# A change to a kernel

A Trainium2 kernel in raw Bass. Each change is traced through the code before it is run; then its result is given, and at the end why.

## The inputs

From the reference program:

~~~python
kernel_name = 'mk_recurrent_d1_jaxref_r4_19575c'
_drawn_inputs = setup_inputs
def setup_inputs(seed: int=0):
    np.random.seed(seed)
    _w = jnp.asarray
    def _L0_attn_setup():
        import jax, jax.numpy as jnp
        import numpy as np
        def soft_clamp(x, lo, hi, sharpness):
            c = (hi + lo) / 2.0
            r = (hi - lo) / 2.0
            xn = (x - c) / (r + 1e-08)
            return jnp.tanh(xn * sharpness) / sharpness * r + c
        key = jax.random.key(seed)
        ks = jax.random.split(key, 7)
        B, L, D, N = (2, 512, 256, 16)
        x = jax.random.normal(ks[0], (B, L, D), dtype=jnp.float32)
        Wdt = jax.random.normal(ks[1], (D, D), dtype=jnp.float32) * 0.02
        bdt = jnp.full((D,), -2.0, dtype=jnp.float32)
        WB = jax.random.normal(ks[2], (N, D), dtype=jnp.float32) * (1.0 / np.sqrt(D))
        WC = jax.random.normal(ks[3], (N, D), dtype=jnp.float32) * (1.0 / np.sqrt(D))
        A_log = jax.random.normal(ks[4], (D, N), dtype=jnp.float32) * 0.1
        Dp = jnp.full((D,), 0.1, dtype=jnp.float32)
        return {'x': x, 'Wdt': Wdt, 'bdt': bdt, 'WB': WB, 'WC': WC, 'A_log': A_log, 'Dp': Dp}
    _L0_attn_in = _L0_attn_setup()
    def _L0_ffn_setup():
        import jax, jax.numpy as jnp
        import numpy as np
        import math
        N_EXP = 8
        TOP_K = 2
        CAPACITY_FACTOR = 1.25
        def _capacity(num_tokens):
            cap = math.floor(TOP_K * CAPACITY_FACTOR * num_tokens / N_EXP)
            cap += cap % 2
            return int(cap)
        key = jax.random.key(seed)
        k1, k2, k3, k4 = jax.random.split(key, 4)
        B, C, d = (4, 256, 256)
        x = jax.random.normal(k1, (B, C, d), dtype=jnp.float32)
        w_g = jax.random.normal(k2, (d, N_EXP), dtype=jnp.float32) * 0.02
        c_fc = jax.random.normal(k3, (N_EXP, d, 4 * d), dtype=jnp.float32) * 0.02
        c_proj = jax.random.normal(k4, (N_EXP, 4 * d, d), dtype=jnp.float32) * 0.02
        return {'x': x, 'w_g': w_g, 'c_fc': c_fc, 'c_proj': c_proj}
    _L0_ffn_in = _L0_ffn_setup()
    _d = {'L0_attn_x': _L0_attn_in['x'], 'L0_attn_Wdt': _L0_attn_in['Wdt'], 'L0_attn_bdt': _L0_attn_in['bdt'], 'L0_attn_WB': _L0_attn_in['WB'], 'L0_attn_WC': _L0_attn_in['WC'], 'L0_attn_A_log': _L0_attn_in['A_log'], 'L0_attn_Dp': _L0_attn_in['Dp'], 'L0_ffn_w_g': _L0_ffn_in['w_g'], 'L0_ffn_c_fc': _L0_ffn_in['c_fc'], 'L0_ffn_c_proj': _L0_ffn_in['c_proj']}
    _x0 = _d['L0_attn_x']
    _d['L0_attn_x'] = jax.random.normal(jax.random.fold_in(jax.random.key(seed), 1), (4, 1024, 256), dtype=_x0.dtype)
    del _x0
    return _d
def setup_inputs(seed=0):
    import zlib
    import numpy as np
    out = dict(_drawn_inputs(seed))
    spreads = {'L0_attn_bdt': (-2.0, 0.6), 'L0_attn_Dp': (0.10000000149011612, 0.6)}
    factors = {'L0_attn_Wdt': 8.0, 'L0_attn_A_log': 8.0}
    for name, (base, spread) in spreads.items():
        noise = np.random.default_rng([zlib.crc32(name.encode()), seed]).standard_normal(out[name].shape)
        drawn = base * np.exp(spread * noise) if base else spread * noise
        out[name] = jnp.asarray(drawn.astype(out[name].dtype))
    for name, factor in factors.items():
        out[name] = (out[name] * factor).astype(out[name].dtype)
    return out
~~~

## The kernel

This version passes the check below. Parts that the changes do not touch are left out, as marked.

~~~python
from contextlib import ExitStack
import concourse.bass as bass
from concourse import mybir
NB, NT, D, NS = 4, 1024, 256, 16
NE, CAP, FF = 8, 1280, 1024
P = 128
DH = D // P
TOK = NB * NT
TILES = TOK // P
CH = NT // P
HALF = 64
NHALF = NT // HALF
BLK = 16
NBLK = NT // BLK
BPB = P // BLK
QUAD = 4
QPB = BLK // QUAD
RING = 2 * BLK
# ... lines 19 to 27 stand in the diff
DT_LO, DT_HI, SHARP = 0.001, 0.1, 0.5
DT_C, DT_R = (DT_HI + DT_LO) / 2, (DT_HI - DT_LO) / 2
# ... lines 30 to 36 stand in the diff
    ctx = ExitStack()
    with ctx:
        def sb(name, shape, dt=f32):
# ... lines 40 to 47 stand in the diff
        ident = sb("ident", [P, P])
        ones = sb("ones", [P, P])
        bsum = sb("bsum", [P, P])
        winmask = sb("winmask", [P, 8])
        zeros = sb("zeros", [P, 2 * D])
        neghalf = sb("neghalf", [P, NB])
        pick = sb("pick", [P, BLK, P])
        dtbias = sb("dtbias", [P, 1])
        a16 = sb("a16", [P, DH * NS])
        be = sb("be", [P, NT, 2])
        ccol = sb("ccol", [P, BLK + NT])
# ... lines 59 to 66 stand in the diff
        def take(n):
            at[0] += n
            assert at[0] <= ARENA, at[0]
            return arena[:, at[0] - n:at[0]]
        SD = NB * DH * HALF
        tanhb = take(2 * P * HALF).rearrange("p (f s t) -> p f s t", f=2, t=HALF)
        stage = take(2 * 2 * SD).rearrange("p (f w s) -> p f w s", f=2, w=2)
        da = take(RING * P).rearrange("p (t d) -> p t d", d=P)
        ur = take(RING * P).rearrange("p (t d) -> p t d", d=P)
        hr = take(RING * P).rearrange("p (t d) -> p t d", d=P)
        win = take(BLK * NG * WIN).rearrange("p (t c g) -> p t c g", g=NG, c=WIN)
        xt = take(DH * TS).rearrange("p (k s) -> p k s", k=DH)
# ... lines 79 to 86 stand in the diff
        vv = take(P)
        junk = take(2 * P).rearrange("p (f d) -> p f d", f=2)
# ... lines 89 to 96 left out
        at2 = [0]
        def lay(n):
            at2[0] += n
            assert at2[0] <= ARENA, at2[0]
            return arena[:, at2[0] - n:at2[0]]
        xnat = lay(TILES * D).rearrange("p (b i d) -> p b i d", b=NB, i=CH)
        xnT = lay(CH * DH * NB * P).rearrange("p (i k b t) -> p i k b t", i=CH, k=DH, b=NB)
        spl = lay(CH * DH * NB * P).rearrange("p (i k m) -> p i k m", i=CH, k=DH)
# ... lines 105 to 111 stand in the diff
        wdt_sb = lay(DH * D).rearrange("p (k m) -> p k m", k=DH)
        wb_sb = lay(DH * 32).rearrange("p (k m) -> p k m", k=DH)
        wc_sb = lay(DH * 32).rearrange("p (k m) -> p k m", k=DH)
        wg_sb = lay(DH * NE).rearrange("p (k m) -> p k m", k=DH)
# ... lines 116 to 119 left out
        JT = TILES
# ... lines 121 to 129 left out
        inc = lay(NE * 2 * JT).rearrange("p (e k j) -> p e k j", e=NE, k=2)
        keepm = lay(NE * 2 * JT).rearrange("p (e k j) -> p e k j", e=NE, k=2)
        lows = lay(P)
        top = lay(2 * JT).rearrange("p (k j) -> p k j", k=2)
# ... lines 134 to 145 stand in the diff
            assert at3[0] <= ARENA, at3[0]
            return arena[:, at3[0] - n:at3[0]]
        GR = 4
        xl = end(2 * GR * D).rearrange("p (f g d) -> p f g d", f=2, g=GR)
        yl = end(2 * GR * D).rearrange("p (f g d) -> p f g d", f=2, g=GR)
        g0 = end(2 * GR * D).rearrange("p (f g d) -> p f g d", f=2, g=GR)
        g1 = end(2 * GR * D).rearrange("p (f g d) -> p f g d", f=2, g=GR)
# ... lines 153 to 155 left out
        ps = [ctx.enter_context(nc.psum_tensor(f"ps{i}", [P, 512], f32)) for i in range(8)]
        ld_x = [sem(f"ld_x{k}") for k in range(CH)]
        ld_w = sem("ld_w")
        ld_v = sem("ld_v")
        memz = sem("memz")
        padz = sem("padz")
# ... lines 162 to 165 left out
        xn_ready = sem("xn_ready")
# ... lines 167 to 172 left out
        sp_ready = sem("sp_ready")
# ... lines 174 to 184 left out
        dxn_ready = sem("dxn_ready")
        dx_done = [sem(f"dx_done{k}") for k in range(2)]
        lg_ps = sem("lg_ps")
        rt_in = sem("rt_in")
# ... lines 189 to 191 left out
        gap_exp = sem("gap_exp")
        route_ready = sem("route_ready")
# ... lines 194 to 200 stand in the diff
        h_ready = sem("h_ready")
        q_ready = sem("q_ready")
# ... lines 203 to 206 left out
        ta_ps = sem("ta_ps")
# ... lines 208 to 211 left out
        tanh_done = sem("tanh_done")
        stage_in = sem("stage_in")
# ... lines 214 to 219 left out
        decay_ready = sem("decay_ready")
        y_out = sem("y_out")
        dx_in = sem("dx_in")
        xrow_in = sem("xrow_in")
        xt_tp = sem("xt_tp")
        xt_in = sem("xt_in")
        mm1_ps = sem("mm1_ps")
        gelu_done = sem("gelu_done")
# ... lines 228 to 233 stand in the diff
        fin_y = [sem(f"fin_y{k}") for k in range(2)]
        fin_g = [sem(f"fin_g{k}") for k in range(2)]
        f_half = sem("f_half")
        f_ready = sem("f_ready")
# ... lines 238 to 246 left out
        for i in range(TPE):
            work += [("up", i, j, 4) for j in range(FC // 2)] + [("turn", i, 0, 1)] + [("down", i, c, 8) for c in range(2)]
        total = sum(w[3] for w in work)
        by_quad, n = [[] for _ in range(P // QUAD)], 0
# ... lines 251 to 256 stand in the diff
            for i in range(CH):
                sp.dma_start(xnat[:, :, i, :], xn_tok[:, :, i, :]).then_inc(ld_x[i], 16)
            sp.dma_start(wdt_sb, wdtT.rearrange("(k p) m -> p k m", p=P)).then_inc(ld_w, 16)
            sp.dma_start(wb_sb, wb.rearrange("(k p) m -> p k m", p=P)).then_inc(ld_w, 16)
            sp.dma_start(wc_sb, wc.rearrange("(k p) m -> p k m", p=P)).then_inc(ld_w, 16)
            sp.dma_start(wg_sb, w_g.rearrange("(k p) m -> p k m", p=P)).then_inc(ld_w, 16)
# ... lines 263 to 274 stand in the diff
                sp.wait_ge(fst_ready, i + 1)
                for h in range(2):
                    sp.dma_start(feed[2 * i + h, :, 0, :].rearrange("p (g t) -> p g t", t=HALF),
                                 dtc[:, i % 2].rearrange("p (g h t) -> p h g t", h=2, t=HALF)[:, h]).then_inc(fst_done[i % 2], 16)
                sp.dma_start(feed[2 * i:2 * i + 2, :, 1, :].rearrange("h p s -> p h s"),
                             dxc[:, i % 2].rearrange("p (h s) -> p h s", h=2)).then_inc(fst_done[i % 2], 16)
            sp.dma_start(feed[NHALF, :, 0, :], dtc[:, 1, 0:SD]).then_inc(fst_done[0], 16)
            sp.dma_start(feed[NHALF, :, 1, :], dxc[:, 1, 0:SD]).then_inc(fst_done[0], 16)
            sp.wait_ge(fst_done[0], 48 * CH // 2 + 32)
            sp.wait_ge(fst_done[1], 48 * CH // 2)
# ... lines 285 to 317 stand in the diff
                        sp.wait_ge(tanh_done, m * 2 + f + 1)
# ... lines 319 to 329 stand in the diff
            sp.wait_ge(decay_ready, NHALF + 1)
            sp.wait_ge(ta_ps, NT // QUAD + 1)
            sp.wait_ge(y_out, 16 * (NBLK + 2) + 1)
            for i in range(CH):
                if i >= 2:
# ... lines 335 to 340 stand in the diff
            sp.wait_ge(o_ready, CH)
# ... lines 342 to 349 stand in the diff
            n = [0]
            def made(ins):
                n[0] += 1
                ins.then_inc(consts, 1)
            g.memset(zeros[:, :], 0.0).then_inc(memz, 1)
# ... lines 355 to 359 left out
            made(g.memset(neghalf[:, :], -0.5))
            made(g.memset(dtbias[:, :], -DT_C * SHARP / (DT_R + 1e-8)))
            made(g.memset(lows, 1.0))
# ... lines 363 to 369 stand in the diff
            pk = pick[:, :, :].rearrange("p t (g n) -> p t g n", g=NG)
            made(g.affine_select(out=pk, in_=pk, compare_op=ALU.not_equal, fill=1.0, base=0,
                                 pattern=[[-NG, BLK], [-1, NG], [0, NS]], channel_multiplier=1))
            q4 = bsum[:, :].rearrange("p (b c) -> p b c", b=NB)
            made(g.affine_select(out=q4, in_=q4, compare_op=ALU.is_ge, fill=0.0, base=0,
                                 pattern=[[-32, NB], [0, 32]], channel_multiplier=1))
            made(g.affine_select(out=winmask[:, :], in_=winmask[:, :], compare_op=ALU.is_ge, fill=0.0, base=0,
                                 pattern=[[-NS, NG]], channel_multiplier=1))
            made(g.affine_select(out=lows, in_=lows, compare_op=ALU.is_gt, fill=0.0, base=0,
                                 pattern=[[1, P]], channel_multiplier=-1))
            made(g.memset(keepm[:, :, 0, 0:1], 0.0))
            pool.wait_ge(consts, n[0])
            made(g.affine_select(out=q4, in_=q4, compare_op=ALU.is_ge, fill=0.0, base=31,
                                 pattern=[[32, NB], [0, 32]], channel_multiplier=-1))
            made(g.affine_select(out=winmask[:, :], in_=winmask[:, :], compare_op=ALU.is_ge, fill=0.0, base=NS - 1,
                                 pattern=[[NS, NG]], channel_multiplier=-1))
            assert n[0] == CONSTS, n[0]
            rs = rstd[:, :].rearrange("p (b i) -> p b i", b=NB)
            for i in range(CH + 3):
                if i < CH:
                    pool.wait_ge(stat_ready, i + 1)
                    g.tensor_tensor(rs[:, :, i], vare[:, i, :], neghalf[:, :], ALU.pow).then_inc(rstd_ready, 1)
                if i >= 3:
# ... lines 393 to 414 stand in the diff
                pool.wait_ge(m_ready, count)
                g.tensor_tensor(sv[:, slot, 1:2], mx, neghalf[:, 0:1], ALU.pow).then_inc(s_ready, 1)
            def windows(half, ccols, count, blk):
                pool.wait_ge(s_ready, count)
                g.tensor_tensor(cs, ccols, sv[:, half * BLK:(half + 1) * BLK, 1], ALU.mult).then_inc(cs_ready, 1)
                pool.wait_ge(cs_ready, blk)
# ... lines 421 to 445 stand in the diff
            links = [0]
            def link(ins):
# ... lines 448 to 486 left out
            dve.wait_ge(consts, CONSTS)
            dve.wait_ge(a_exp, 1)
            v.tensor_scalar(a16[:, :], alog, -1.0 / 16.0, None, ALU.mult).then_inc(a_ready, 1)
            hops = [0]
            def hop(ins):
                hops[0] += 1
                ins.then_inc(rt_chain, 1)
# ... lines 494 to 500 stand in the diff
                hop(v.tensor_reduce(out=top[:, k, :], in_=cur.rearrange("p e j -> p j e"), axis=AX.X, op=ALU.max))
                hop(v.tensor_tensor(tmp, cur, top[:, k, :].unsqueeze(1).broadcast_to([P, NE, JT]), ALU.is_equal))
                hop(v.tensor_tensor(tmp, tmp, iom, ALU.mult))
# ... lines 504 to 516 left out
            hop(v.tensor_tensor_scan(inc.rearrange(kj), keepm.rearrange(kj), tot.rearrange(kj), 0.0, ALU.mult, ALU.add))
            hop(v.tensor_tensor(inc, inc, tot, ALU.subtract))
            hop(v.tensor_tensor(inc, inc, ps[7][:, :].rearrange("p (e k j) -> p e k j", e=NE, k=2), ALU.add))
# ... lines 520 to 534 stand in the diff
                v.tensor_copy(dsb, ps[5][:, P:2 * P]).then_inc(e_chain, 1)
                dve.wait_ge(e_chain, i + 1)
                v.scalar_tensor_tensor(be[:, cols, 1], ps[5][:, 0:P], 1.0 / CLAMP ** 2, dsb, ALU.mult, ALU.mult).then_inc(e_used, 1)
            dve.wait_ge(bc_sb, CH)
            for i in range(CH):
# ... lines 540 to 547 left out
                v.tensor_tensor(dxc[:, i % 2].rearrange("p (t b k) -> p k b t", b=NB, k=DH),
                                dtc[:, i % 2].rearrange("p (k b t) -> p k b t", k=DH, b=NB), xnT[:, i], ALU.mult).then_inc(fst_ready, 1)
# ... lines 550 to 556 stand in the diff
            dve.wait_ge(loop_go, 5)
            for s_, c_ in ((T_ready, BLK), (v_ready, BLK), (ac_ready, BLK), (m_ready, BLK), (h_ready, BLK), (q_ready, BLK)):
                dve.sem_inc(s_, c_)
# ... lines 560 to 595 left out
            def last_product(i):
# ... lines 597 to 600 left out
                v.tensor_tensor(sl[:, f], sl[:, f], yl[:, f], ALU.mult).then_inc(f_mul, 1)
                dve.wait_ge(f_mul, i + 1)
                if i >= 2:
                    dve.wait_ge(o_out[f], 16 * (i // 2))
# ... lines 605 to 611 stand in the diff
                    v.tensor_scalar(fm[:, f, b, :], g0[:, f, b, :], wsel[:, 0, b * CH + i:b * CH + i + 1], None,
                                    ALU.mult).then_inc(f_half, 1)
                for b in range(NB):
                    dve.wait_ge(f_half, NB * i + b + 1)
                    v.scalar_tensor_tensor(fm[:, f, b, :], g1[:, f, b, :], wsel[:, 1, b * CH + i:b * CH + i + 1],
                                           fm[:, f, b, :], ALU.mult, ALU.add).then_inc(f_ready, 1)
# ... lines 618 to 621 left out
        def _(act):
# ... lines 623 to 629 left out
            act.wait_ge(consts, CONSTS)
            a.activation(alog, alog, ACT.Tanh, scale=0.1).then_inc(a_tanh, 1)
# ... lines 632 to 637 stand in the diff
                    last = a.activation(xnT[:, i, k].rearrange("p b t -> p (b t)"), ps[TURN_BANKS[i % 2][k]][:, :], ACT.Copy)
                last.then_inc(xt_sb, 1)
            turned(0)
            for i in range(CH):
# ... lines 642 to 646 left out
                for k in range(DH):
                    a.activation(rel[:, i % 2, k, :], ps[2 + k][:, :], ACT.Relu, bias=bdt_sb[:, k:k + 1])
                    last = a.activation(spl[:, i, k, :], ps[2 + k][:, :], ACT.Abs, bias=bdt_sb[:, k:k + 1])
                last.then_inc(z_used, 1)
                act.wait_ge(z_used, i + 1)
                link(a.activation(spl[:, i], spl[:, i], ACT.Exp, scale=-1.0))
                a.activation(spl[:, i], spl[:, i], ACT.Ln, bias=1.0).then_inc(sp_half, 1)
# ... lines 654 to 659 stand in the diff
                if i + 2 < CH:
                    soft_clamp(i + 2)
                if i == 0:
# ... lines 663 to 672 stand in the diff
            act.sem_inc(da_done, 2)
# ... lines 674 to 702 stand in the diff
                a.activation(ysb, ps[3][:, 0:P], ACT.Copy).then_inc(y_sb, 1)
            with act.Fori(0, CH) as m:
                for g in range(BPB):
                    half, f = g % 2, g // 4
                    act.wait_ge(q_ready, m * P + (g * BLK + 1))
                    a.activation(ring_be[:, half * BLK:(half + 1) * BLK, :], be[:, bass.ds(m * P + g * BLK, BLK), :],
                                 ACT.Copy).then_inc(be_stage, 1)
                    for q in range(QPB):
# ... lines 711 to 724 left out
                        for kind, i, j, _ in by_quad[g * QPB + q]:
                            if kind == "up":
                                if j == 0:
                                    act.wait_ge(mm2_ps, m * (TPE * 2) + (i * 2 + 1))
                                act.wait_ge(mm1_ps, m * (TPE * FC // 2) + (i * FC // 2 + j + 2))
                                a.activation(hid[:, 2 * j:2 * j + 2, :].rearrange("p c s -> p (c s)"), ps[4 + j % 2][:, :],
                                             ACT.Gelu).then_inc(gelu_done, 1)
                            elif kind == "turn":
                                act.wait_ge(xt_tp, m * TPE + (i + 2))
# ... lines 734 to 740 stand in the diff
                        if g % 4 == 0 and q == 0:
                            act.wait_ge(stage_in, m * 32 + (16 * (f + 2)))
                            act.wait_ge(ta_ps, m * (P // QUAD) + (f * (HALF // QUAD) + 1))
                        last = tanh_ops(1 - f, 2 * (QPB * (g % 4) + q), 2)
                    if g % 4 == 3:
                        last.then_inc(tanh_done, 1)
                        act.wait_ge(tanh_done, m * 2 + (f + 2))
# ... lines 748 to 757 left out
        def _(pe):
# ... lines 759 to 770 left out
            for i in range(CH):
# ... lines 772 to 789 left out
                for b in range(NB):
                    j = b * CH + i
                    for k in range(DH):
                        last = t.matmul(ps[6][:, j * NE:(j + 1) * NE], xnT[:, i, k, b, :], wg_sb[:, k, :],
                                        start=k == 0, stop=k == DH - 1)
                if i == CH - 1:
                    last.then_inc(lg_ps, 1)
            pe.wait_ge(rt_in, 1)
# ... lines 798 to 803 stand in the diff
                    pe.wait_ge(e_used, i)
                for b in range(NB):
                    for k in range(DH):
                        t.matmul(ps[5][32 * b:32 * b + 32, 0:P], ones[:, 0:32], sq[:, k, b * P:(b + 1) * P],
# ... lines 808 to 813 stand in the diff
            pe.sem_inc(mm1_ps, 1)
            pe.sem_inc(mm2_ps, 1)
            pe.sem_inc(y_done, 1)
            pe.sem_inc(ta_ps, 1)
            def turn_rows(n):
                for k in range(DH):
# ... lines 820 to 832 stand in the diff
                pe.wait_ge(dx_in, (n + 1) * 16)
                t.matmul(ps[3][:, 0:P], ident[:, :], dxt, start=True, stop=False)
                for j in range(BLK):
                    last = t.matmul(ps[3][:, 0:P], win[:, j, BLK - 1 - j:2 * BLK - 1 - j, :].rearrange("p c g -> p (c g)"), hr[:, half * BLK + j, :],
                                    start=False, stop=j == BLK - 1)
                last.then_inc(y_done, 1)
            pe.wait_ge(h_ready, BLK + 1)
            with pe.Fori(0, CH) as m:
                for g in range(BPB):
# ... lines 842 to 845 left out
                    for q in range(QPB):
# ... lines 847 to 858 left out
                        for kind, i, j, _ in by_quad[g * QPB + q]:
                            if kind == "up":
                                if j == 0:
                                    if i == 0:
                                        pe.wait_ge(wf_in, m * 16 + 16)
                                    pe.wait_ge(xt_in, m * TPE + (i + 1))
                                pe.wait_ge(gelu_done, m * (TPE * FC // 2) + (i * FC // 2 + j + 1))
                                for c in range(2):
                                    for k in range(DH):
                                        last = t.matmul(ps[4 + j % 2][:, c * TS:(c + 1) * TS],
                                                        wf[:, k, (2 * j + c) * P:(2 * j + c + 1) * P], xt[:, k, :],
# ... lines 870 to 876 stand in the diff
                                    if i == 0:
                                        pe.wait_ge(wp_in, m * 16 + 16)
                                    pe.wait_ge(gelu_done, m * (TPE * FC // 2) + ((i + 1) * FC // 2 + 2))
                                    pe.wait_ge(ye_sb, m * TPE + (i + 1))
                                for k in range(FC):
                                    last = t.matmul(ps[7][:, j * D:(j + 1) * D], hid[:, k, j * P:(j + 1) * P], wp[:, k, :],
# ... lines 883 to 923 left out
~~~

## The check

Each version is built for the chip and then run in the instruction-level simulator with its race detector on. The run must end, and the outputs must be finite and agree with the reference within bounds. A version can fail by a data race, a semaphore race, a deadlock, NaN or inf, wrong values, a read of memory that it has not written, or a refusal by the build. The simulator fills memory that was never written with NaN and refuses most reads of bytes that still belong to an earlier tile.

## Change 1, to the kernel above

~~~diff
--- before.py
+++ after.py
@@ -19,9 +19,8 @@
 SLOTS = NE * CAP
 TS = 256
 TPE = CAP // TS
-PADROWS = 2 * TS
-TRASH = SLOTS + PADROWS
-XE_ROWS = TRASH + 2 * TOK
+SC = SLOTS // P
+EC = CAP // P
 YPAD = 2 * BLK
 FC = FF // P
 CLAMP = 20.0
@@ -30,7 +29,7 @@
 WIN = 2 * BLK - 1
 NG = NB * DH
 TURN_BANKS = ((0, 1), (5, 7))
-CONSTS = 20
+CONSTS = 22
 def build(nc, x, wdtT, bdt, wb, wc, a_log, dpar, w_g, c_fc, c_proj, out):
     f32, bf16, i32 = mybir.dt.float32, mybir.dt.bfloat16, mybir.dt.int32
     ALU, ACT, AX = mybir.AluOpType, mybir.ActivationFunctionType, mybir.AxisListType
@@ -40,8 +39,8 @@
             return ctx.enter_context(nc.sbuf_tensor(name, shape, dt))
         def sem(name):
             return ctx.enter_context(nc.semaphore(name))
-        xe = nc.dram_tensor("xe", (XE_ROWS, D), f32, kind="Internal").ap()
-        ye = nc.dram_tensor("ye", (SLOTS, D), f32, kind="Internal").ap()
+        xnd = nc.dram_tensor("xnd", (TOK + P, D), f32, kind="Internal").ap()
+        moe = nc.dram_tensor("moe", (2 * TOK + P, D), f32, kind="Internal").ap()
         feed = nc.dram_tensor("feed", (NHALF + 1, P, 2, NB * DH * HALF), f32, kind="Internal").ap()
         dx = nc.dram_tensor("dx", (NT + YPAD, NB, D), f32, kind="Internal").ap()
         ys = nc.dram_tensor("ys", (NT + YPAD, NB, D), f32, kind="Internal").ap()
@@ -59,8 +58,10 @@
         mv = sb("mv", [P, TILES, 2])
         rstd = sb("rstd", [P, TILES])
         wsel = sb("wsel", [P, 2, TILES])
-        src_i = sb("src_i", [P, 2, TILES], i32)
-        dst_i = sb("dst_i", [P, 2, TILES], i32)
+        slot_src = sb("slot_src", [P, SC + EC], i32)
+        slot_dst = sb("slot_dst", [P, SC], i32)
+        src_now = sb("src_now", [P, EC], i32)
+        dst_now = sb("dst_now", [P, EC], i32)
         ARENA = 40704
         arena = sb("arena", [P, ARENA])
         at = [0]
@@ -79,8 +80,8 @@
         hid = take(FC * TS).rearrange("p (k s) -> p k s", k=FC)
         xrow = take(2 * D).rearrange("p (c d) -> p c d", c=2)
         yrow = take(2 * D).rearrange("p (c d) -> p c d", c=2)
-        wf = sb("wf", [P, DH, FF])
-        wp = sb("wp", [P, FC, D])
+        wf = sb("wf", [P, DH, FF])[:, :, :]
+        wp = sb("wp", [P, FC, D])[:, :, :]
         ysb = take(P)
         xin = take(P)
         dxt = take(P)
@@ -105,7 +106,7 @@
         rel = lay(2 * DH * NB * P).rearrange("p (f k m) -> p f k m", f=2, k=DH)
         dtc = lay(2 * 2 * SD).rearrange("p (f s) -> p f s", f=2)
         dxc = lay(2 * 2 * SD).rearrange("p (f s) -> p f s", f=2)
-        sq = lay(DH * NB * P).rearrange("p (k m) -> p k m", k=DH)
+        sq = rel[:, 0]
         sqb = lay(P)
         dsb = lay(P)
         dxn = lay(2 * NB * D).rearrange("p (f b d) -> p f b d", f=2, b=NB)
@@ -134,12 +135,25 @@
         eix = lay(2 * JT).rearrange("p (k j) -> p k j", k=2)
         rank = lay(2 * JT).rearrange("p (k j) -> p k j", k=2)
         keep = lay(2 * JT).rearrange("p (k j) -> p k j", k=2)
-        row = lay(2 * JT).rearrange("p (k j) -> p k j", k=2)
-        trash = lay(2 * JT).rearrange("p (k j) -> p k j", k=2)
-        trash_i = lay(2 * JT).bitcast(i32).rearrange("p (k j) -> p k j", k=2)
+        lo = lay(2 * JT).rearrange("p (k j) -> p k j", k=2)
+        hi = lay(2 * JT).rearrange("p (k j) -> p k j", k=2)
+        rank_i = lay(2 * JT).bitcast(i32).rearrange("p (k j) -> p k j", k=2)
+        lo_i = lay(2 * JT).bitcast(i32).rearrange("p (k j) -> p k j", k=2)
+        hi_i = lay(2 * JT).bitcast(i32).rearrange("p (k j) -> p k j", k=2)
+        rowid = lay(2 * JT).rearrange("p (k j) -> p k j", k=2)
+        rowid_i = lay(2 * JT).bitcast(i32).rearrange("p (k j) -> p k j", k=2)
+        cols_i = lay(P).bitcast(i32)
+        cols = lay(P)
+        pcol = lay(1)
+        acc = lay(SC)
+        free = lay(SC)
+        dt0 = lay(SD)
+        lohot = wp.rearrange("p k d -> p (k d)").rearrange("p (f n c) -> p f n c", f=2, n=8)
+        wflat = wf.rearrange("p k d -> p (k d)")
+        hihot = wflat[:, 0:8 * SC].rearrange("p (n c) -> p n c", n=8)
+        hirow = wflat[:, 8 * SC:24 * SC].rearrange("p (f n c) -> p f n c", f=2, n=8)
         pw = lay(4 * JT).rearrange("p (k j) -> p k j", k=4)
         alog = lay(DH * NS)
-        prologue_words = at2[0]
         at3 = [0]
         def end(n):
             at3[0] += n
@@ -194,7 +208,14 @@
         a_tanh = sem("a_tanh")
         a_exp = sem("a_exp")
         a_ready = sem("a_ready")
-        scat_done = sem("scat_done")
+        xn_out = sem("xn_out")
+        lo_ready = sem("lo_ready")
+        hi_half = sem("hi_half")
+        hi_ready = sem("hi_ready")
+        hot_used = sem("hot_used")
+        slots_ready = sem("slots_ready")
+        dt0_ready = sem("dt0_ready")
+        rows_staged = sem("rows_staged")
         loop_go = sem("loop_go")
         init_win = sem("init_win")
         T_ready = sem("T_ready")
@@ -228,6 +249,7 @@
         mm2_ps = sem("mm2_ps")
         ye_sb = sem("ye_sb")
         ye_out = sem("ye_out")
+        yrow_free = sem("yrow_free")
         wf_in = sem("wf_in")
         wp_in = sem("wp_in")
         fin_x = [sem(f"fin_x{k}") for k in range(2)]
@@ -251,6 +273,18 @@
         for w in work:
             by_quad[min(P // QUAD - 1, (n + w[3] // 2) * (P // QUAD) // total)].append(w)
             n += w[3]
+        at_step = {}
+        for qd, items in enumerate(by_quad):
+            for kind, i, j, _ in items:
+                if kind == "turn" or (kind == "down" and j == 1):
+                    for c in range(2):
+                        k = qd * QUAD - BLK + 2 * QUAD
+                        while k in at_step:
+                            k += 1
+                        at_step[k] = (kind, i, c)
+        freed_at = {k + 6: i for k, (kind, i, c) in at_step.items() if kind == "down" and c == 1}
+        assert max(freed_at) < P and not set(freed_at) & set(at_step), (freed_at, at_step)
+        assert min(at_step) >= 0 and max(at_step) < P, at_step
         block = ctx.enter_context(nc.Block())
         @block.sync
         def _(sp):
@@ -263,12 +297,9 @@
             sp.dma_start(bdt_sb, bdt.rearrange("(k p) -> p k", p=P), allow_slow_non_contiguous=True).then_inc(ld_v, 16)
             sp.dma_start(alog.rearrange("p (k n) -> p k n", k=DH), a_log.rearrange("(k p) n -> p k n", p=P)).then_inc(ld_v, 16)
             sp.dma_start(dpb, dpar.rearrange("(a d) -> a d", a=1).broadcast_to([P, D])).then_inc(ld_v, 16)
-            sp.wait_ge(memz, 1)
-            sp.dma_start(xe[0:TRASH, :].rearrange("(r p) d -> p r d", p=P),
-                         zeros[:, 0:D].unsqueeze(1).broadcast_to([P, TRASH // P, D])).then_inc(padz, 16)
-            for b in range(NB):
-                sp.dma_start(dx[0:YPAD, b, :], zeros[0:YPAD, 0:D]).then_inc(padz, 16)
-            for i in range(CH):
+            for i in range(CH):
+                sp.wait_ge(xn_ready, i + 1)
+                sp.dma_start(xnd[0:TOK, :].rearrange("(b i p) d -> p b i d", p=P, i=CH)[:, :, i, :], xnat[:, :, i, :]).then_inc(xn_out, 16)
                 sp.wait_ge(dxn_ready, i + 1)
                 sp.dma_start(dx_tok[:, i], dxn[:, i % 2]).then_inc(dx_done[i % 2], 16)
             for i in range(CH):
@@ -285,33 +316,22 @@
             for k in range(2):
                 sp.wait_ge(dx_done[k], 16 * CH // 2)
             sp.sem_inc(loop_go, 1)
+            sp.wait_ge(padz, 16 * (NB + 3))
             sp.wait_ge(loop_go, 5)
             sp.sem_inc(y_out, 1)
-            sp.sem_inc(ye_out, 1)
             sp.dma_start(stage[:, 0, :, :], feed[0]).then_inc(stage_in, 16)
-            sp.dma_start(xrow, xe[0:TS, :].rearrange("(c p) d -> p c d", p=P)).then_inc(xrow_in, 16)
-            sp.wait_ge(xt_tp, 1)
-            sp.dma_start(xrow, xe[TS:2 * TS, :].rearrange("(c p) d -> p c d", p=P)).then_inc(xrow_in, 16)
+            sp.wait_ge(stage_in, 16)
             def load_dx(n, at):
                 sp.wait_ge(y_done, n + 1)
                 sp.dma_start(dxt, dx[at, :, :].rearrange("t b (k d) -> (t b k) d", k=DH)).then_inc(dx_in, 16)
             def store_y(n, at):
                 sp.wait_ge(y_sb, n + 1)
                 sp.dma_start(ys[at, :, :].rearrange("t b (k d) -> (t b k) d", k=DH), ysb).then_inc(y_out, 16)
-            def experts_rows(m, kind, i, j):
-                if kind == "turn":
-                    sp.wait_ge(xt_tp, m * TPE + i + 2)
-                    sp.dma_start(xrow, xe[bass.ds(m * CAP + (i + 2) * TS, TS), :]
-                                 .rearrange("(c p) d -> p c d", p=P)).then_inc(xrow_in, 16)
-                if kind == "down" and j == 1:
-                    sp.wait_ge(ye_sb, m * TPE + i + 2)
-                    sp.dma_start(ye[bass.ds(m * CAP + i * TS, TS), :]
-                                 .rearrange("(c p) d -> p c d", p=P), yrow).then_inc(ye_out, 16)
             with sp.Fori(0, CH) as m:
                 sp.wait_ge(mm1_ps, m * (TPE * FC // 2) + 1)
-                sp.dma_start(wf[:, :, :], c_fc[bass.ds(m, 1), :, :].rearrange("e (k p) f -> p (e k) f", p=P)).then_inc(wf_in, 16)
+                sp.dma_start(wf, c_fc[bass.ds(m, 1), :, :].rearrange("e (k p) f -> p (e k) f", p=P)).then_inc(wf_in, 16)
                 sp.wait_ge(mm2_ps, m * (TPE * 2) + 1)
-                sp.dma_start(wp[:, :, :], c_proj[bass.ds(m, 1), :, :].rearrange("e (k p) d -> p (e k) d", p=P)).then_inc(wp_in, 16)
+                sp.dma_start(wp, c_proj[bass.ds(m, 1), :, :].rearrange("e (k p) d -> p (e k) d", p=P)).then_inc(wp_in, 16)
                 for g in range(BPB):
                     if g % 4 == 0:
                         f = g // 4
@@ -319,11 +339,7 @@
                         sp.dma_start(stage[:, 1 - f, :, :].rearrange("p w s -> p (w s)"),
                                      feed[bass.ds(m * 2 + f + 1, 1), :, :, :].rearrange("h p w s -> p (h w s)")).then_inc(stage_in, 16)
                     load_dx(m * BPB + g, bass.ds(m * P + g * BLK, BLK))
-                    for kind, i, j, _ in sum(by_quad[g * QPB:g * QPB + 2], []):
-                        experts_rows(m, kind, i, j)
                     store_y(m * BPB + g, bass.ds(m * P + g * BLK, BLK))
-                    for kind, i, j, _ in sum(by_quad[g * QPB + 2:(g + 1) * QPB], []):
-                        experts_rows(m, kind, i, j)
             for n in range(NBLK, NBLK + 2):
                 load_dx(n, slice(n * BLK, (n + 1) * BLK))
                 store_y(n, slice(n * BLK, (n + 1) * BLK))
@@ -335,6 +351,11 @@
                     sp.wait_ge(o_ready, i - 1)
                 sp.dma_start(xl[:, i % 2], xn_tok[:, :, i, :]).then_inc(fin_x[i % 2], 16)
                 sp.dma_start(yl[:, i % 2], ys_tok[:, i]).then_inc(fin_y[i % 2], 16)
+                if i == 0:
+                    sp.wait_ge(ye_out, 32 * NE * TPE)
+                for k, to in enumerate((g0, g1)):
+                    sp.dma_start(to[:, i % 2], moe[k * TOK:(k + 1) * TOK, :].rearrange("(b i p) d -> p b i d", p=P, i=CH)[:, :, i, :])\
+                        .then_inc(fin_g[i % 2], 16)
                 if i >= 1:
                     sp.wait_ge(o_ready, i)
                     sp.dma_start(out_tok[:, :, i - 1, :], ol[:, (i - 1) % 2]).then_inc(o_out[(i - 1) % 2], 16)
@@ -342,8 +363,7 @@
             sp.dma_start(out_tok[:, :, CH - 1, :], ol[:, (CH - 1) % 2]).then_inc(o_out[(CH - 1) % 2], 16)
             for k in range(2):
                 sp.wait_ge(o_out[k], 16 * CH // 2)
-            sp.wait_ge(padz, 16 * (NB + 1))
-            sp.wait_ge(ye_out, 16 * NE * TPE + 1)
+            sp.wait_ge(xn_out, 16 * CH)
         @block.gpsimd
         def _(pool):
             g = nc.gpsimd
@@ -363,7 +383,9 @@
             made(g.memset(keepm, 1.0))
             made(g.memset(ccol[:, 0:BLK], 0.0))
             made(g.iota(iom_i, pattern=[[1, NE], [0, JT]], base=-NE, channel_multiplier=0))
-            made(g.iota(trash_i, pattern=[[TOK, 2], [P, JT]], base=TRASH, channel_multiplier=1))
+            made(g.iota(rowid_i, pattern=[[TOK, 2], [P, JT]], base=-2 * TOK, channel_multiplier=1))
+            made(g.iota(cols_i, pattern=[[1, P]], base=0, channel_multiplier=0))
+            made(g.memset(slot_src[:, SC:], 0))
             pool.wait_ge(consts, n[0])
             made(g.affine_select(out=ident[:, :], in_=ident[:, :], compare_op=ALU.not_equal, fill=1.0, base=0,
                                  pattern=[[-1, P]], channel_multiplier=1))
@@ -393,22 +415,34 @@
                     c = i - 3
                     pool.wait_ge(sp_half, c + 1)
                     g.tensor_tensor(spl[:, c], spl[:, c], rel[:, c % 2], ALU.add).then_inc(sp_ready, 1)
-            pool.wait_ge(padz, 16 * (NB + 1))
-            pool.wait_ge(route_ready, 1)
-            pool.wait_ge(xn_ready, CH)
-            for b in range(NB):
-                for i in range(CH):
-                    for k in range(2):
-                        g.indirect_dma_start(
-                            out=xe, out_offset=bass.IndirectOffsetOnAxis(ap=dst_i[:, k, b * CH + i:b * CH + i + 1], axis=0),
-                            in_=xnat[:, b, i, :], in_offset=None,
-                            bounds_check=XE_ROWS - 1, oob_is_err=True).then_inc(scat_done, 16)
-            pool.wait_ge(scat_done, 16 * 2 * TILES)
+            for n in range(CH):
+                pool.wait_ge(hi_half, n + 1)
+                if n >= 2:
+                    pool.wait_ge(hot_used, n - 1)
+                g.tensor_tensor(hirow[:, n % 2], hihot,
+                                rowid.rearrange("p k j -> p (k j)")[:, 8 * n:8 * (n + 1)].unsqueeze(2).broadcast_to([P, 8, SC]),
+                                ALU.mult).then_inc(hi_ready, 1)
             pool.sem_inc(loop_go, 1)
             pool.wait_ge(loop_go, 5)
             g.memset(win, 0.0).then_inc(init_win, 1)
             g.memset(sv, 1.0).then_inc(init_win, 1)
             pool.wait_ge(init_win, 2)
+            def gather(c, rows):
+                g.indirect_dma_start(out=xrow[:, c, :], out_offset=None, in_=xnd,
+                                     in_offset=bass.IndirectOffsetOnAxis(ap=rows, axis=0),
+                                     bounds_check=TOK + P - 1, oob_is_err=True).then_inc(xrow_in, 16)
+            def scatter(c, rows):
+                g.indirect_dma_start(out=moe, out_offset=bass.IndirectOffsetOnAxis(ap=rows, axis=0),
+                                     in_=yrow[:, c, :], in_offset=None,
+                                     bounds_check=2 * TOK + P - 1, oob_is_err=True).then_inc(ye_out, 16)
+            pool.wait_ge(slots_ready, 1)
+            pool.wait_ge(xn_out, 16 * CH)
+            pool.wait_ge(padz, 16 * (NB + 3))
+            gather(0, slot_src[:, 0:1])
+            gather(1, slot_src[:, 1:2])
+            pool.wait_ge(xt_tp, 1)
+            gather(0, slot_src[:, 2:3])
+            gather(1, slot_src[:, 3:4])
             pool.sem_inc(win_ready, 1)
             pool.sem_inc(s_ready, BLK)
             def scale_of(slot, count):
@@ -421,25 +455,34 @@
                 pool.wait_ge(y_done, blk + 1)
                 g.tensor_tensor(win[:, :, BLK - 1, :], cs.unsqueeze(2).broadcast_to([P, BLK, NG]),
                                 winmask[:, :].unsqueeze(1).broadcast_to([P, BLK, NG]), ALU.mult).then_inc(win_ready, 1)
-            with pool.Fori(0, NT // RING) as r:
-                for k in range(RING):
-                    scale_of((k - 1) % RING, r * RING + (k + 1 + BLK))
+            with pool.Fori(0, CH) as m:
+                for k in range(P):
+                    if k in at_step and at_step[k][2] == 0:
+                        kind, i, _ = at_step[k]
+                        if kind == "turn":
+                            pool.wait_ge(xt_tp, m * TPE + (i + 2))
+                        else:
+                            pool.wait_ge(ye_sb, m * TPE + (i + 2))
+                    if k in freed_at:
+                        pool.wait_ge(ye_out, m * (32 * TPE) + 32 * (freed_at[k] + 1))
+                    scale_of((k - 1) % RING, m * P + (k + 1 + BLK))
                     if k % BLK == 0:
-                        windows(1 - k // BLK, ccol[:, bass.ds(r * RING + k, BLK)], r * RING + (k + 1 + BLK), r * 2 + (k // BLK + 1))
+                        windows(1 - k // BLK % 2, ccol[:, bass.ds(m * P + k, BLK)], m * P + (k + 1 + BLK), m * BPB + (k // BLK + 1))
+                    if k == 1:
+                        pool.wait_ge(xrow_in, m * (32 * TPE) + 64)
+                        g.tensor_copy(src_now[:, :], slot_src[:, bass.ds(m * EC + 4, EC)]).then_inc(rows_staged, 1)
+                        g.tensor_copy(dst_now[:, :], slot_dst[:, bass.ds(m * EC, EC)]).then_inc(rows_staged, 1)
+                        pool.wait_ge(rows_staged, m * 2 + 2)
+                    if k in freed_at:
+                        pool.sem_inc(yrow_free, 1)
+                    if k in at_step:
+                        kind, i, c = at_step[k]
+                        if kind == "turn":
+                            gather(c, src_now[:, 2 * i + c:2 * i + c + 1])
+                        else:
+                            scatter(c, dst_now[:, 2 * i + c:2 * i + c + 1])
             scale_of(RING - 1, NT + 1 + BLK)
             windows(1, ccol[:, NT:NT + BLK], NT + 1 + BLK, NBLK + 1)
-            pool.wait_ge(ye_out, 16 * NE * TPE + 1)
-            pool.wait_ge(decay_ready, NHALF + 1)
-            pool.wait_ge(ta_ps, NT // QUAD + 1)
-            for i in range(CH):
-                if i >= 2:
-                    pool.wait_ge(f_ready, NB * (i - 1))
-                for b in range(NB):
-                    for k, to in enumerate((g0, g1)):
-                        g.indirect_dma_start(
-                            out=to[:, i % 2, b, :], out_offset=None, in_=ye,
-                            in_offset=bass.IndirectOffsetOnAxis(ap=src_i[:, k, b * CH + i:b * CH + i + 1], axis=0),
-                            bounds_check=SLOTS - 1, oob_is_err=True).then_inc(fin_g[i % 2], 16)
         @block.vector
         def _(dve):
             v = nc.vector
@@ -494,7 +537,9 @@
                 dve.wait_ge(rt_chain, hops[0])
             dve.wait_ge(lg_ps, 1)
             hop(v.tensor_copy(iom, iom_i))
-            hop(v.tensor_copy(trash, trash_i))
+            hop(v.tensor_copy(rowid, rowid_i))
+            hop(v.tensor_copy(cols, cols_i))
+            hop(v.tensor_scalar(pcol, rowid[:, 0, 0:1], float(2 * TOK), None, ALU.add))
             hop(v.tensor_copy(lg, ps[6][:, 0:NE * JT].rearrange("p (j e) -> p e j", e=NE)))
             for k in range(2):
                 cur = lg if k == 0 else lgw
@@ -520,15 +565,29 @@
             hop(v.tensor_tensor(inc, inc, ohf, ALU.mult))
             hop(v.tensor_reduce(out=rank, in_=inc.rearrange("p e k j -> p k j e"), axis=AX.X, op=ALU.add))
             hop(v.tensor_scalar(keep, rank, float(CAP), None, ALU.is_lt))
-            hop(v.tensor_scalar(row, eix, float(NE), float(CAP), ALU.add, ALU.mult))
-            hop(v.tensor_tensor(row, row, rank, ALU.add))
-            hop(v.tensor_tensor(rank, row, keep, ALU.mult))
-            hop(v.tensor_copy(src_i[:, :, :], rank))
-            hop(v.tensor_tensor(row, row, trash, ALU.subtract))
-            hop(v.tensor_tensor(row, row, keep, ALU.mult))
-            hop(v.tensor_tensor(row, row, trash, ALU.add))
-            v.tensor_copy(dst_i[:, :, :], row)
+            hop(v.tensor_copy(rank_i, rank))
+            v.tensor_scalar(lo_i, rank_i, P - 1, None, ALU.bitwise_and)
+            hop(v.tensor_scalar(hi_i, rank_i, P.bit_length() - 1, None, ALU.logical_shift_right))
+            v.tensor_copy(lo, lo_i)
+            v.tensor_copy(hi, hi_i)
+            hop(v.tensor_scalar(eix, eix, float(NE), float(EC), ALU.add, ALU.mult))
+            hop(v.scalar_tensor_tensor(hi, hi, 1.0, eix, ALU.add, ALU.add))
+            hop(v.tensor_tensor(hi, hi, keep, ALU.mult))
+            v.tensor_scalar(hi, hi, -1.0, None, ALU.add).then_inc(rt_in, 1)
             v.tensor_tensor(wsel[:, :, :], pw[:, 2:4, :], keep, ALU.mult).then_inc(route_ready, 1)
+            def one_hot(n):
+                def each(a, c):
+                    return a.rearrange("p k j -> p (k j)")[:, 8 * n:8 * (n + 1)].unsqueeze(2).broadcast_to([P, 8, c])
+                if n >= 2:
+                    dve.wait_ge(hot_used, n - 1)
+                v.tensor_tensor(lohot[:, n % 2], cols.unsqueeze(1).broadcast_to([P, 8, P]), each(lo, P), ALU.is_equal)\
+                    .then_inc(lo_ready, 1)
+                if n >= 1:
+                    dve.wait_ge(hi_ready, n)
+                else:
+                    dve.wait_ge(rt_in, 2)
+                v.tensor_tensor(hihot, cols[:, 0:SC].unsqueeze(1).broadcast_to([P, 8, SC]), each(hi, SC), ALU.is_equal)\
+                    .then_inc(hi_half, 1)
             def norm_of_input(i):
                 cols = slice(i * P, (i + 1) * P)
                 dve.wait_ge(e_ps, i + 1)
@@ -550,7 +609,20 @@
                 if i >= 1:
                     norm_of_input(i - 1)
                 v.tensor_tensor(sqb, be[:, i * P:(i + 1) * P, 0], be[:, i * P:(i + 1) * P, 0], ALU.mult).then_inc(sqb_ready, 1)
+                one_hot(i)
+                if i == 0:
+                    v.tensor_scalar(dt0.rearrange("p (g t) -> p g t", t=HALF),
+                                    spl[:, 0].rearrange("p k (b h t) -> p h (k b) t", b=NB, h=2)[:, 0],
+                                    DT_R / SHARP, DT_C, ALU.mult, ALU.add).then_inc(dt0_ready, 1)
             norm_of_input(CH - 1)
+            dve.wait_ge(hot_used, CH)
+            hop(v.tensor_scalar(acc, ps[7][:, 0:SC], float(2 * TOK), None, ALU.add))
+            hop(v.tensor_scalar(free, acc, float(2 * TOK), pcol, ALU.is_equal, ALU.mult))
+            hop(v.tensor_tensor(acc, acc, free, ALU.add))
+            v.tensor_copy(slot_dst[:, :], acc)
+            hop(v.tensor_scalar(free, acc, float(TOK), -float(TOK), ALU.is_ge, ALU.mult))
+            hop(v.tensor_tensor(free, free, acc, ALU.add))
+            v.tensor_copy(slot_src[:, 0:SC], free).then_inc(slots_ready, 1)
             dve.wait_ge(e_used, CH)
             dve.wait_ge(route_ready, 1)
             dve.sem_inc(loop_go, 1)
@@ -605,7 +677,7 @@
                 v.tensor_tensor(ol[:, f], sl[:, f], xl[:, f], ALU.add).then_inc(o_ready, 1)
             for i in range(CH):
                 f = i % 2
-                dve.wait_ge(fin_g[f], 16 * 2 * NB * (i // 2 + 1))
+                dve.wait_ge(fin_g[f], 32 * (i // 2 + 1))
                 if i >= 2:
                     dve.wait_ge(silu_done, i - 1)
                 for b in range(NB):
@@ -632,6 +704,14 @@
             act.wait_ge(a_tanh, 1)
             a.activation(alog, alog, ACT.Exp, scale=10.0).then_inc(a_exp, 1)
             a.preload_act_table_set("natural_log_exp_and_others")
+            act.wait_ge(memz, 1)
+            act.wait_ge(ld_x[CH - 1], 16)
+            for k in range(2):
+                act.dma_start(moe[k * TOK:(k + 1) * TOK, :].rearrange("(r p) d -> p r d", p=P),
+                              zeros[:, 0:D].unsqueeze(1).broadcast_to([P, TILES, D])).then_inc(padz, 16)
+            act.dma_start(xnd[TOK:TOK + P, :], zeros[:, 0:D]).then_inc(padz, 16)
+            for b in range(NB):
+                act.dma_start(dx[0:YPAD, b, :], zeros[0:YPAD, 0:D]).then_inc(padz, 16)
             def turned(i):
                 act.wait_ge(xt_ps, i + 1)
                 for k in range(DH):
@@ -654,6 +734,13 @@
             def soft_clamp(i):
                 act.wait_ge(sp_ready, i + 1)
                 a.activation(spl[:, i], spl[:, i], ACT.Tanh, bias=dtbias[:, :], scale=SHARP / (DT_R + 1e-8)).then_inc(th_ready, 1)
+            def tanh_ops(f, first, count, dt_=None):
+                src = (stage[:, f, 0, :] if dt_ is None else dt_).rearrange("p (k b t) -> p b k t", b=NB, k=DH)
+                dst = tanhb[:, f, :, :].rearrange("p (b k n) t -> p b k n t", b=NB, k=DH)
+                for c in range(first, first + count):
+                    k, n_ = divmod(c, NS)
+                    last = a.activation(dst[:, :, k, n_, :], src[:, :, k, :], ACT.Tanh, scale=a16[:, c:c + 1])
+                return last
             soft_clamp(0)
             soft_clamp(1)
             for i in range(CH):
@@ -663,10 +750,19 @@
                     act.wait_ge(gap_ready, 1)
                     a.activation(pw[:, 3, :], pw[:, 0, :], ACT.Exp).then_inc(gap_exp, 1)
                 act.wait_ge(fst_ready, i + 1)
+                if i == 0:
+                    act.wait_ge(sp_ready, CH)
                 if i >= 1:
                     act.wait_ge(e_ps, i)
                 a.activation(sq.rearrange("p k (b t) -> p k b t", b=NB), dxc[:, i % 2].rearrange("p (t b k) -> p k b t", b=NB, k=DH),
                              ACT.Square).then_inc(sq_ready, 1)
+                if i == 0:
+                    act.wait_ge(xn_out, 16 * CH)
+                    act.wait_ge(dxn_ready, CH)
+                    act.wait_ge(a_ready, 1)
+                    act.wait_ge(dt0_ready, 1)
+                last = tanh_ops(0, 4 * i, 4, dt0)
+            last.then_inc(tanh_done, 1)
             act.wait_ge(sq_ready, CH)
             act.sem_inc(loop_go, 1)
             act.wait_ge(loop_go, 5)
@@ -674,29 +770,20 @@
             act.sem_inc(u_done, 1)
             act.sem_inc(gelu_done, 2)
             act.sem_inc(ye_sb, 1)
-            def tanh_ops(f, first, count):
-                src = stage[:, f, 0, :].rearrange("p (k b t) -> p b k t", b=NB, k=DH)
-                dst = tanhb[:, f, :, :].rearrange("p (b k n) t -> p b k n t", b=NB, k=DH)
-                for c in range(first, first + count):
-                    k, n_ = divmod(c, NS)
-                    last = a.activation(dst[:, :, k, n_, :], src[:, :, k, :], ACT.Tanh, scale=a16[:, c:c + 1])
-                return last
+            act.sem_inc(yrow_free, 1)
             def decay_ops(f):
                 for c in range(4):
                     flat = tanhb[:, f, c * 32:(c + 1) * 32, :].rearrange("p s t -> p (s t)")
                     last = a.activation(flat, flat, ACT.Exp, scale=16.0)
                 return last
-            act.wait_ge(a_ready, 1)
-            act.wait_ge(stage_in, 16)
-            tanh_ops(0, 0, DH * NS).then_inc(tanh_done, 1)
             act.wait_ge(tanh_done, 1)
             decay_ops(0).then_inc(decay_ready, 1)
-            act.wait_ge(xt_tp, 1)
-            a.activation(xt.rearrange("p k s -> p (k s)"), ps[6][:, :], ACT.Copy).then_inc(xt_in, 1)
             def inputs_out_of_psum(n):
                 act.wait_ge(x_ps, n + 1)
                 a.activation(xin, ps[3][:, P:2 * P], ACT.Copy).then_inc(x_sb, 1)
             inputs_out_of_psum(0)
+            act.wait_ge(xt_tp, 1)
+            a.activation(xt.rearrange("p k s -> p (k s)"), ps[6][:, :], ACT.Copy).then_inc(xt_in, 1)
             def y_out_of_psum(n):
                 act.wait_ge(y_done, n + 2)
                 act.wait_ge(y_out, n * 16 + 1)
@@ -734,7 +821,7 @@
                                 a.activation(xt.rearrange("p k s -> p (k s)"), ps[6][:, :], ACT.Copy).then_inc(xt_in, 1)
                             elif j == 1:
                                 act.wait_ge(mm2_ps, m * (TPE * 2) + (i * 2 + 3))
-                                act.wait_ge(ye_out, m * (16 * TPE) + (i * 16 + 1))
+                                act.wait_ge(yrow_free, m * TPE + (i + 1))
                                 a.activation(yrow.rearrange("p c d -> p (c d)"), ps[7][:, :], ACT.Copy).then_inc(ye_sb, 1)
                         if q == QPB - 1:
                             inputs_out_of_psum(m * BPB + (g + 1))
@@ -798,6 +885,13 @@
             flat = ohb.rearrange("p e k j -> p (e k j)")
             t.matmul(ps[7][:, :], lows, flat, start=True, stop=True)
             t.matmul(ps[6][:, :], ones[:, :], flat, start=True, stop=True).then_inc(rank_ps, 1)
+            def slots(n):
+                pe.wait_ge(lo_ready, n + 1)
+                pe.wait_ge(hi_ready, n + 1)
+                for c in range(8):
+                    last = t.matmul(ps[7][:, 0:SC], lohot[:, n % 2, c, :], hirow[:, n % 2, c, :],
+                                    start=n == 0 and c == 0, stop=n == CH - 1 and c == 7)
+                last.then_inc(hot_used, 1)
             for i in range(CH):
                 pe.wait_ge(sq_ready, i + 1)
                 if i >= 1:
@@ -808,6 +902,7 @@
                                  start=k == 0, stop=k == DH - 1)
                 pe.wait_ge(sqb_ready, i + 1)
                 t.matmul(ps[5][:, P:2 * P], bsum[:, :], sqb, start=True, stop=True).then_inc(e_ps, 1)
+                slots(i)
             pe.wait_ge(e_ps, CH)
             pe.sem_inc(loop_go, 1)
             pe.wait_ge(loop_go, 5)
@@ -820,13 +915,13 @@
                     for c in range(2):
                         last = t.transpose(ps[6][:, k * TS + c * P:k * TS + (c + 1) * P], xrow[:, c, k * P:(k + 1) * P], ident[:, :])
                 return last
-            pe.wait_ge(xrow_in, 16)
-            turn_rows(0).then_inc(xt_tp, 1)
             def turn_inputs(f, block_):
                 c = block_ * P
                 return t.transpose(ps[3][:, P:2 * P], stage[:, f, 1, c:c + P], ident[:, :])
             pe.wait_ge(stage_in, 16)
             turn_inputs(0, 0).then_inc(x_ps, 1)
+            pe.wait_ge(xrow_in, 32)
+            turn_rows(0).then_inc(xt_tp, 1)
             def output(n, count, half):
                 pe.wait_ge(win_ready, n + 1)
                 pe.wait_ge(h_ready, count)
@@ -870,7 +965,7 @@
                                                         start=k == 0, stop=k == DH - 1)
                                 last.then_inc(mm1_ps, 1)
                             elif kind == "turn":
-                                pe.wait_ge(xrow_in, m * (16 * TPE) + 16 * (i + 2))
+                                pe.wait_ge(xrow_in, m * (32 * TPE) + 32 * (i + 2))
                                 turn_rows(i + 1).then_inc(xt_tp, 1)
                             else:
                                 if j == 0:
~~~

### Trace

1. Inventory, in diff order.
 - Constants: SC=80, EC=10; CONSTS 20→22.
 - DRAM: `xe`, `ye` become `xnd` (4096+128 rows) and `moe` (8192+128 rows).
 - SBUF: `slot_src` [P,90], `slot_dst` [P,80], `src_now`/`dst_now` [P,10]; `sq` aliases `rel[:, 0]`; one-hot views lie in `wp`/`wf`; new arena scratch includes `dt0`.
 - New semaphores and the `at_step`/`freed_at` tables.
 - SP: stores `xnd`; expert row DMAs go; it loads g0/g1.
 - Pool: one-hot product, gathers and scatters, loop over CH with P steps.
 - DVE: slot table. ACT: pad DMAs, early tanh. PE: `slots`, reordered start.

2. Constants and views. The trash iota is replaced by one rowid iota, and `cols_i` and the `slot_src` memset are added: +2, so 22 agrees. `lohot` needs 2·8·128=2048 words and `wp` holds 2048. `hihot` is words 0–639 and `hirow` 640–1919 of `wf`'s 2048.

3. Slot arithmetic. `lo = rank & 127`, `hi = rank >> 7`, then `(hi+1+10·e)·keep − 1`: a dropped token gets −1 and matches no column of 0..79. Rowid runs −8192..−1, so an occupied slot is never 0. After `+8192`, an empty slot reads 8192 and becomes 8192+p. `slot_src` subtracts 4096 where acc≥4096: second choices give their token, empty slots give 4096+p, a zeroed row of `xnd`. Maximum rows are 4223 and 8319, equal to both bounds. Unsynchronised `lo_i`, `lo` and `hi` writes are each followed by a `hop` on the same queue, which is strict FIFO.

4. One-hot pipeline. For n=0 DVE waits `rt_in` 2, its own mark on the final `hi`. For n=1 it waits `hi_ready` 1 before rewriting `hihot`. For n=2, `hot_used` 1 frees `lohot[0]`, and Pool waits the same for `hirow[0]`. For n=7, `hot_used` 6. PE issues `slots(i)` after `e_ps` i+1, and DVE's `norm_of_input(i-1)` needs only `e_ps` i: no cycle. Bank 7 opens with start at n=0,c=0 only; the other matmuls of this loop go to bank 5. DVE reads bank 7 after `hot_used` 8, which also protects `wf`/`wp` from the later weight DMAs.

5. `sq` on `rel[:, 0]`. Pool reads `rel` until `sp_ready` 8; `act.wait_ge(sp_ready, CH)` closes it.

6. Early tanh. `tanhb[:, 0]` is arena words 0–8191, exactly `xnat`. Its DMA reader is closed by `xn_out` 128, the dxn computation by `dxn_ready` 8, the transposes through `sp_ready` 8. `dt0` comes from the h=0 half in (k b) t order, matching `feed[0]`. DVE writes it after `one_hot(0)`, which needs nothing from ACT's later iterations.

7. Pads. ACT issues 2+1+4=7 DMAs; Pool and SP both wait `16 * (NB + 3)`=112. The gathers, scatters and dx loads all follow.

8. `at_step`. One tile is 33 units, total 165. Turn quads are 3, 9, 15, 22, 28, giving k=4, 28, 52, 80, 104 and the next step each. Second-down quads are 5, 12, 18, 24, 31, giving k=12, 40, 64, 88, 116 and the next. `freed_at` is 19, 47, 71, 95, 123. The asserts hold, and every gather follows the k=1 staging.

9. Counts. PE wants 32 for tile 0, then 64 at m=0,i=0; two gathers give 32 and two more after `xt_tp` 1 give 64. At m=1,k=1 Pool waits 224=64+160, all prior gathers, before rewriting `src_now`; the wait at k=123 for 160 on `ye_out` frees `dst_now`. At m=7 the copy reads columns 74..83; 80..83 were memset to 0, a legal repeated source row.

10. Can Pool hang waiting for PE while DVE waits for Pool? PE's quad 3 stands for recurrence step 12, and the work appears to run one block ahead, about step −4; Pool waits at 4, eight steps later. `yrow_free` for tile 1 comes at k=19 and is needed near 32; tile 4 needs k=95 near 108; the next expert's tile 0 needs 123 near 132. The PE waits that set this lead are left out, so only the printed margin supports it.

11. Pool's window half: `1 - k // BLK % 2` parses as 1−((k//16)%2), as before, and blk becomes m·8+k//16+1.

12. Do scatters collide? At i=4 the c=0 and c=1 scatters are one step apart with no `ye_out` wait between them. Columns 8 and 9 of an expert with about 1024 tokens are mostly empty, so both name row 8192+p. The Trainium skill's page on DMA says two DMAs through one engine are not ordered, so these are unordered writes to the same DRAM bytes. The old scatter gave each row its own trash row. No reader touches rows 8192 and up: `moe[k * TOK:(k + 1) * TOK, :]` stops at 8191, so values are safe. Whether the detector resolves runtime rows on one queue is not shown.

13. Does DVE signal too early? `dve.sem_inc(loop_go, 1)` follows waits on `e_used` and `route_ready`, not on `slots_ready`. The last copy reads `free` in the arena. The skill's PSUM page says a sequencer increment fires after dispatch, so Pool's `memset(sv...)` could run beside that read if `sv` overlaps `free`; both offsets depend on left-out lines. ACT's last tanh on `dt0` is similar, followed by its own `tanh_done` wait. Neither overlap can be established.

14. Final loads. SP already waits `decay_ready`, `ta_ps` and `y_out`, then `ye_out` 1280=32·40 before reading `moe`. For i≥2 `o_ready` i−1 frees the g0/g1 slot. DVE expects 32 per trip: two DMAs of 16. `sp.wait_ge(stage_in, 16)` keeps stage loads from sharing increments now that ACT's wait is gone.

15. Space. The arena loses 1024+192 words and gains 1377, net +161; outside it, +62 words per partition. The totals cannot be formed from the printed lines.

16. Weighing. Counts, aliases and values close. The riskiest new access is the pair of unordered trash-row scatters in step 12, harmless in value but a possible race report; step 13 ranks after it. The early write over `xnat` is closed by `act.wait_ge(xn_out, 16 * CH)` and its neighbours. The forecast is a pass, with a data race as the main alternative.

Verdict before the run: it passes the check (chance of passing: 64 in 100).

### Result

The version failed with a data race.

~~~text
RaceCondition: Single-core race (core 0)
WRITE(moe) without proper synchronization with prior op WRITE(moe) that updates ye_out to 144, but this WRITE only waited on ye_out >= 128. Both are SDMA packets (numbered per (queue, engine) ring, over the whole run, in the order their producers registered them): prior is packet #22 on SWDGE queue 0 (qPoolDynamic) engine 0; current is packet #23 on SWDGE queue 0 (qPoolDynamic) engine 0: same ring (engine 0), but no packet from #22 up to (not including) #23 carries DMB or WB, and a bit on the later packet itself orders nothing before it. Remedy: DMB or WB on the earlier packet (or one between  [cut]
Prior Instruction I-1144 :  PL DMACopy out=[dt.float32@moe_set:[[256, 8320], [1, 256]]] in=[dt.float32@arena_set+37760:[[40704, 128], [1, 256]], dt.int32@dst_now_set+8:[[10, 128], [1, 1]], R[Pool_val_8319_1142]] queue=qPoolDynamic mode=Copy oob_is_err=True cce_op=AluOpType.bypass single_packet=False ant_dge_precooked=False  update:S[ye_out]+=16
Current Instruction I-1151 :  PL DMACopy out=[dt.float32@moe_set:[[256, 8320], [1, 256]]] in=[dt.float32@arena_set+38016:[[40704, 128], [1, 256]], dt.int32@dst_now_set+9:[[10, 128], [1, 1]], R[Pool_val_8319_1149]] queue=qPoolDynamic mode=Copy oob_is_err=True cce_op=AluOpType.bypass single_packet=False ant_dge_precooked=False  update:S[ye_out]+=16
~~~

## Trying a fix

Step 12 found this fault: I-1144 is the `c` 0 scatter from `dst_now` column 8 (`ye_out` to 144), I-1151 the `c` 1 scatter from column 9, ordered only to 128. The second must wait for the first; the tile's later `freed_at` wait covers every other pair.

~~~diff
--- before.py
+++ after.py
@@ -481,4 +481,6 @@
                             gather(c, src_now[:, 2 * i + c:2 * i + c + 1])
                         else:
+                            if c == 1:
+                                pool.wait_ge(ye_out, m * (32 * TPE) + (32 * i + 16))
                             scatter(c, dst_now[:, 2 * i + c:2 * i + c + 1])
             scale_of(RING - 1, NT + 1 + BLK)
~~~

For expert 0, tile 4 the new wait asks for 144, exactly what the first scatter brings. Only that scatter can be outstanding then, and it needs nothing from Pool afterwards, so no new cycle arises. Tiles and experts are separated by waits for 32 per tile. No space or count changes. The failing run had already passed the prologue and most of expert 0; the remaining risk is the later experts, the final loads and the values. Chance of passing: 83 in 100.

The patched version passed the check.

The run confirms that the new wait on `ye_out` removes the reported race and that no other check fails; the patched version was not run on a chip. It cures the fault. It gives up the overlap of a tile's two scatters, also for tiles whose rows are disjoint, and holds Pool at that step of the recurrence. The printed scatters show no other place to mend.

## Why change 1 failed

The deciding rule is in the message and in the Trainium skill's DMA page: one engine's queue does not order two writes, and the completion semaphore does. Before the change a dropped token's row came from `trash`, so no two scatters shared a trash row.

On a chip the values would survive: `moe[k * TOK:(k + 1) * TOK, :]` stops at row 8191, so no one reads the contested rows. Only the checker objects.

The trace in hindsight. Step 12 left the decisive point open: "Whether the detector resolves runtime rows on one queue is not shown". Step 16 then weighed the pair as "harmless in value but a possible race report". The check fails unordered writes to the same DRAM bytes, with no exemption for bytes that nobody reads, and the rule that step 12 cited leaves these writes unordered. The average of exactly 1024 picks per expert (`2 * TOK` picks over `NE` experts) made the shared rows certain: some expert has at most 1024 picks, which leaves its columns 8 and 9 empty. Step 16 ranked the pair as the riskiest access, but its forecast of a pass was the false step: it should have forecast this race.

The recounts in steps 2, 3, 8, 9 and 15 hold. Step 13's suspicion about the `loop_go` increment, which does not wait on `slots_ready`, is untouched by the patched version and drew no report in its passing run; that settles nothing about the chip.

To carry over. Where two DMAs may write the same bytes, as when scatters share a set of trash rows, check that something orders the second after the first has completed, such as a wait on the first one's semaphore, even if the bytes are never read: the checker counts write against write.
